# A change to a kernel

A Trainium2 kernel in Tile. Each change is traced through the code before it is run; then its result is given, and at the end why.

## The reference

~~~python
import numpy as np
import jax
import jax.numpy as jnp
def _softmax(x, axis=-1):
    return jax.nn.softmax(x, axis=axis)
def _gelu(x):
    return jax.nn.gelu(x, approximate=True)
def _silu(x):
    return jax.nn.silu(x)
def _sigmoid(x):
    return jax.nn.sigmoid(x)
def _layernorm(x, axis=-1, eps=1e-05):
    m = jnp.mean(x, axis=axis, keepdims=True)
    v = jnp.var(x, axis=axis, keepdims=True)
    return (x - m) / jnp.sqrt(v + eps)
def _scatter_add(tgt, idx, src, axis=0):
    return tgt.at[idx].add(src)
def _segment_sum(src, seg, n):
    return jax.ops.segment_sum(src, seg, n)
kernel_name = 'mk_seq_postln_d1_jaxref_r8_642313'
def setup_inputs(seed: int=0):
    np.random.seed(seed)
    _w = jnp.asarray
    def _L0_attn_setup():
        import jax, jax.numpy as jnp
        import numpy as np
        D_MODEL = 128
        NUM_HEADS = 16
        HEAD_DIM = D_MODEL // NUM_HEADS
        ALPHA = 1.0
        key = jax.random.key(seed)
        ks = jax.random.split(key, 9)
        B, T, D = (2, 256, D_MODEL)
        s = 1.0 / np.sqrt(D)
        inp = {'x': jax.random.normal(ks[0], (B, T, D), dtype=jnp.float32), 'Wq': jax.random.uniform(ks[1], (D, D), jnp.float32, -s, s), 'bq': jax.random.uniform(ks[2], (D,), jnp.float32, -s, s), 'Wk': jax.random.uniform(ks[3], (D, D), jnp.float32, -s, s), 'bk': jax.random.uniform(ks[4], (D,), jnp.float32, -s, s), 'Wv': jax.random.uniform(ks[5], (D, D), jnp.float32, -s, s), 'bv': jax.random.uniform(ks[6], (D,), jnp.float32, -s, s), 'Wo': jax.random.uniform(ks[7], (D, D), jnp.float32, -s, s), 'bo': jax.random.uniform(ks[8], (D,), jnp.float32, -s, s)}
        return inp
    _L0_attn_in = _L0_attn_setup()
    def _L0_ffn_setup():
        import jax, jax.numpy as jnp
        import numpy as np
        D_IN, D_HID = (128, 512)
        def _ternary(key, shape):
            return jax.random.randint(key, shape, -1, 2).astype(jnp.float32)
        def _tlin(x, w, s):
            return jnp.einsum('bsi,oi->bso', x, w) * s
        key = jax.random.key(seed)
        ks = jax.random.split(key, 12)
        inv = lambda fan: 1.0 / np.sqrt(fan).astype(np.float32)
        return {'x': jax.random.normal(ks[0], (4, 256, D_IN), dtype=jnp.float32), 'w1_w': _ternary(ks[1], (D_HID, D_IN)), 'w1_s': jax.random.uniform(ks[2], (D_HID,), dtype=jnp.float32) * inv(D_IN), 'w2_w': _ternary(ks[3], (D_HID, D_IN)), 'w2_s': jax.random.uniform(ks[4], (D_HID,), dtype=jnp.float32) * inv(D_IN), 'h1_w': _ternary(ks[5], (D_HID, D_HID)), 'h1_s': jax.random.uniform(ks[6], (D_HID,), dtype=jnp.float32) * inv(D_HID), 'h2_w': _ternary(ks[7], (D_HID, D_HID)), 'h2_s': jax.random.uniform(ks[8], (D_HID,), dtype=jnp.float32) * inv(D_HID), 'w3_w': _ternary(ks[9], (D_IN, D_HID)), 'w3_s': jax.random.uniform(ks[10], (D_IN,), dtype=jnp.float32) * inv(D_HID)}
    _L0_ffn_in = _L0_ffn_setup()
    _d = {'L0_attn_x': _L0_attn_in['x'], 'L0_attn_Wq': _L0_attn_in['Wq'], 'L0_attn_bq': _L0_attn_in['bq'], 'L0_attn_Wk': _L0_attn_in['Wk'], 'L0_attn_bk': _L0_attn_in['bk'], 'L0_attn_Wv': _L0_attn_in['Wv'], 'L0_attn_bv': _L0_attn_in['bv'], 'L0_attn_Wo': _L0_attn_in['Wo'], 'L0_attn_bo': _L0_attn_in['bo'], 'L0_ffn_w1_w': _L0_ffn_in['w1_w'], 'L0_ffn_w1_s': _L0_ffn_in['w1_s'], 'L0_ffn_w2_w': _L0_ffn_in['w2_w'], 'L0_ffn_w2_s': _L0_ffn_in['w2_s'], 'L0_ffn_h1_w': _L0_ffn_in['h1_w'], 'L0_ffn_h1_s': _L0_ffn_in['h1_s'], 'L0_ffn_h2_w': _L0_ffn_in['h2_w'], 'L0_ffn_h2_s': _L0_ffn_in['h2_s'], 'L0_ffn_w3_w': _L0_ffn_in['w3_w'], 'L0_ffn_w3_s': _L0_ffn_in['w3_s']}
    _x0 = _d['L0_attn_x']
    _d['L0_attn_x'] = jax.random.normal(jax.random.fold_in(jax.random.key(seed), 1), (32, 256, 128), dtype=_x0.dtype)
    del _x0
    return _d
def reference(L0_attn_x, L0_attn_Wq, L0_attn_bq, L0_attn_Wk, L0_attn_bk, L0_attn_Wv, L0_attn_bv, L0_attn_Wo, L0_attn_bo, L0_ffn_w1_w, L0_ffn_w1_s, L0_ffn_w2_w, L0_ffn_w2_s, L0_ffn_h1_w, L0_ffn_h1_s, L0_ffn_h2_w, L0_ffn_h2_s, L0_ffn_w3_w, L0_ffn_w3_s):
    def _L0_attn_ref(x, Wq, bq, Wk, bk, Wv, bv, Wo, bo):
        import jax, jax.numpy as jnp
        import numpy as np
        D_MODEL = 128
        NUM_HEADS = 16
        HEAD_DIM = D_MODEL // NUM_HEADS
        ALPHA = 1.0
        B, T, D = x.shape
        H, hd = (NUM_HEADS, HEAD_DIM)
        def split_heads(y):
            return y.reshape(B, T, H, hd).transpose(0, 2, 1, 3)
        Q = split_heads(x @ Wq.T + bq)
        K = split_heads(x @ Wk.T + bk)
        V = split_heads(x @ Wv.T + bv)
        scores = jnp.einsum('bhid,bhjd->bhij', Q, K) / jnp.sqrt(jnp.float32(hd))
        t = jnp.arange(T)
        delta = t[:, None] - t[None, :]
        causal_mask = delta < 0
        decay = jnp.where(causal_mask, 0.0, -delta.astype(jnp.float32) ** ALPHA)
        scores = jnp.where(causal_mask, -jnp.inf, scores) + decay
        attn = jax.nn.softmax(scores, axis=-1)
        out = jnp.einsum('bhij,bhjd->bhid', attn, V)
        out = out.transpose(0, 2, 1, 3).reshape(B, T, D)
        return out @ Wo.T + bo
    def _L0_ffn_ref(x, w1_w, w1_s, w2_w, w2_s, h1_w, h1_s, h2_w, h2_s, w3_w, w3_s):
        import jax, jax.numpy as jnp
        import numpy as np
        D_IN, D_HID = (128, 512)
        def _ternary(key, shape):
            return jax.random.randint(key, shape, -1, 2).astype(jnp.float32)
        def _tlin(x, w, s):
            return jnp.einsum('bsi,oi->bso', x, w) * s
        h = jax.nn.silu(_tlin(x, w1_w, w1_s)) * _tlin(x, w2_w, w2_s)
        h = jax.nn.gelu(_tlin(h, h1_w, h1_s), approximate=False)
        h = jax.nn.gelu(_tlin(h, h2_w, h2_s), approximate=False)
        return _tlin(h, w3_w, w3_s)
    x = L0_attn_x
    x = _layernorm(x + _L0_attn_ref(x, L0_attn_Wq, L0_attn_bq, L0_attn_Wk, L0_attn_bk, L0_attn_Wv, L0_attn_bv, L0_attn_Wo, L0_attn_bo), axis=-1)
    x = _layernorm(x + _L0_ffn_ref(x, L0_ffn_w1_w, L0_ffn_w1_s, L0_ffn_w2_w, L0_ffn_w2_s, L0_ffn_h1_w, L0_ffn_h1_s, L0_ffn_h2_w, L0_ffn_h2_s, L0_ffn_w3_w, L0_ffn_w3_s), axis=-1)
    return x
_drawn_inputs = setup_inputs
def setup_inputs(seed=0):
    import zlib
    import numpy as np
    out = dict(_drawn_inputs(seed))
    spreads = {}
    factors = {'L0_attn_bq': 8.0,
     'L0_attn_bk': 8.0,
     'L0_ffn_w1_w': 8.0,
     'L0_ffn_w1_s': 8.0,
     'L0_ffn_w2_w': 8.0,
     'L0_ffn_w2_s': 8.0,
     'L0_ffn_h1_w': 8.0,
     'L0_ffn_h1_s': 8.0,
     'L0_ffn_h2_w': 8.0,
     'L0_ffn_h2_s': 8.0,
     'L0_ffn_w3_w': 8.0,
     'L0_ffn_w3_s': 8.0}
    for name, (base, spread) in spreads.items():
        noise = np.random.default_rng([zlib.crc32(name.encode()), seed]).standard_normal(out[name].shape)
        drawn = base * np.exp(spread * noise) if base else spread * noise
        out[name] = jnp.asarray(drawn.astype(out[name].dtype))
    for name, factor in factors.items():
        out[name] = (out[name] * factor).astype(out[name].dtype)
    return out
~~~

## The kernel

This version passes the check below.

~~~python
from contextlib import ExitStack
import concourse.bass as bass
import concourse.tile as tile
from concourse import mybir
from concourse.masks import make_identity
from concourse._compat import with_exitstack
F32 = mybir.dt.float32
F32R = mybir.dt.float32r
BF16 = mybir.dt.bfloat16
AF = mybir.ActivationFunctionType
ALU = mybir.AluOpType
AX = mybir.AxisListType
PSUM = bass.MemoryType.PSUM
P = 128
B, T, D = 32, 256, 128
H, HD = 16, 8
W = 8
EXTRA, ROWS1, ROWS2 = 60, 62, 64
G, C = 4, 4
HID = 512
KC = HID // P
NPAIR = B // 2
TOK = 2 * T
NT = TOK // P
BIG = -(2.0**100)
EPS = 1e-5
@with_exitstack
def tile_attn_ffn(
    ctx: ExitStack,
    tc: tile.TileContext,
    x: bass.AP,
    wqT: bass.AP,
    wkT: bass.AP,
    wvT: bass.AP,
    woT: bass.AP,
    bq: bass.AP,
    bk: bass.AP,
    bv: bass.AP,
    bo: bass.AP,
    w1T: bass.AP,
    w2T: bass.AP,
    h1T: bass.AP,
    h2T: bass.AP,
    w3T: bass.AP,
    s1: bass.AP,
    s2: bass.AP,
    sh1: bass.AP,
    sh2: bass.AP,
    s3: bass.AP,
    out: bass.AP,
):
    nc = tc.nc
    const = ctx.enter_context(tc.tile_pool(name="const", bufs=1))
    xv = x.rearrange("(n t p) d -> n p t d", t=NT, p=P)
    ov = out.rearrange("(n t p) d -> n p t d", t=NT, p=P)
    xpool = ctx.enter_context(tc.tile_pool(name="xin", bufs=4))
    stats = ctx.enter_context(tc.tile_pool(name="stats", bufs=3))
    def load_x(n):
        t = xpool.tile([P, NT, D], F32, name=f"x_{n}", tag="x")
        nc.sync.dma_start(out=t, in_=xv[n])
        return t
    xs = {0: load_x(0)}
    ident = const.tile([P, P], F32, name="ident")
    make_identity(nc, ident)
    ident_b = const.tile([P, P], BF16, name="ident_b")
    nc.vector.tensor_copy(ident_b, ident)
    half = const.tile([P, NT], F32, name="half")
    nc.gpsimd.memset(half, -0.5)
    qs = [const.tile([P, W, TOK], F32R, name=f"qs{i}") for i in range(2)]
    ks = [const.tile([P, W, TOK], F32R, name=f"ks{i}") for i in range(2)]
    for eng, t in ((nc.vector, qs[0]), (nc.gpsimd, ks[0]), (nc.vector, qs[1]), (nc.gpsimd, ks[1])):
        eng.memset(t.bitcast(F32), 0.0)
    wq_sb = const.tile([P, D], F32, name="wq_sb")
    wk_sb = const.tile([P, D], F32, name="wk_sb")
    bq_sb = const.tile([P, 1], F32, name="bq_sb")
    bk_sb = const.tile([P, 1], F32, name="bk_sb")
    wv_sb = const.tile([P, D], F32, name="wv_sb")
    bv_sb = const.tile([P, D], F32, name="bv_sb")
    wo_sb = const.tile([P, D], F32, name="wo_sb")
    bo_sb = const.tile([P, D], F32, name="bo_sb")
    tri_q = const.tile([P, P], BF16, name="tri_q")
    tri_k = const.tile([P, P], BF16, name="tri_k")
    with tc.tile_pool(name="setup", bufs=1) as setup:
        raws = []
        for src, nm in ((wqT, "q"), (wkT, "k")):
            raw = setup.tile([P, D], F32, name=f"raw{nm}")
            nc.scalar.dma_start(out=raw, in_=src)
            raws.append(raw)
        for dst, src in ((bq_sb, bq), (bk_sb, bk)):
            for p in range(2):
                nc.scalar.dma_start(
                    out=dst[64 * p : 64 * p + 64, :],
                    in_=src.rearrange("(f p) d e -> p d e f", p=2)[p],
                )
        nc.scalar.dma_start(out=wv_sb, in_=wvT)
        nc.scalar.dma_start(out=bv_sb, in_=bv.to_broadcast([P, D]))
        nc.scalar.dma_start(out=bo_sb, in_=bo.to_broadcast([P, D]))
        for a in range(G):
            nc.scalar.dma_start(
                out=wo_sb[C * HD * a : C * HD * (a + 1), :],
                in_=woT[:, :, a, :].rearrange("c d o -> (c d) o"),
            )
        for raw, dst in zip(raws, (wq_sb, wk_sb)):
            nc.vector.tensor_copy(
                dst.rearrange("i (p d g) -> i p d g", p=2, g=W),
                raw.rearrange("i (g p d) -> i p d g", p=2, g=W),
            )
        nc.vector.tensor_scalar(wq_sb, wq_sb, HD**-0.5, None, ALU.mult)
        nc.vector.tensor_scalar(bq_sb, bq_sb, HD**-0.5, None, ALU.mult)
        def numbers(rows, step, nm):
            t = setup.tile([rows, TOK], F32, name=nm)
            nc.gpsimd.iota(
                t, pattern=[[0, 2], [step, T]], base=0, channel_multiplier=0,
                allow_small_or_imprecise_dtypes=True,
            )
            return t
        qrows, krows = numbers(2 * W, -1, "minus_i"), numbers(4 * W, 1, "j")
        nc.gpsimd.affine_select(
            out=qrows, in_=qrows, pattern=[[0, TOK]], base=-W, channel_multiplier=1,
            compare_op=ALU.is_ge, fill=1.0,
        )
        nc.gpsimd.affine_select(
            out=krows, in_=krows, pattern=[[0, TOK]], base=W - 1, channel_multiplier=-1,
            compare_op=ALU.is_ge, fill=1.0,
        )
        for i in range(2):
            for p in range(2):
                for dst, rows, k in ((qs[i], qrows, 2), (ks[i], krows, 4)):
                    at = 64 * p + EXTRA
                    nc.sync.dma_start(out=dst[at : at + k, :, :].bitcast(F32), in_=rows)
        zero = setup.tile([P, P], F32, name="zero")
        nc.gpsimd.memset(zero, 0.0)
        for dst, sign, nm in ((tri_q, 1, "q"), (tri_k, -1, "k")):
            tr = setup.tile([P, P], F32, name=f"tr{nm}")
            nc.gpsimd.affine_select(
                out=tr, in_=zero, pattern=[[-sign, P]], base=0, channel_multiplier=sign,
                compare_op=ALU.is_ge, fill=BIG,
            )
            nc.vector.tensor_copy(dst, tr)
    vaug = []
    for i in range(2):
        t = const.tile([P, NT, H, 32], F32, name=f"vaug{i}")
        nc.gpsimd.memset(t, 0.0)
        nc.gpsimd.memset(t[:, :, :, HD : HD + 1], 1.0)
        vaug.append(t)
    w1_sb = const.tile([P, HID], F32, name="w1_sb")
    w2_sb = const.tile([P, HID], F32, name="w2_sb")
    h1_sb = const.tile([P, KC, HID], F32, name="h1_sb")
    h2_sb = const.tile([P, KC, HID], F32, name="h2_sb")
    w3_sb = const.tile([P, KC, D], F32, name="w3_sb")
    s3_sb = const.tile([P, D], F32, name="s3_sb")
    sc = {}
    nc.gpsimd.dma_start(out=w1_sb, in_=w1T)
    nc.gpsimd.dma_start(out=w2_sb, in_=w2T)
    for nm, src in (("s1", s1), ("s2", s2), ("sh1", sh1), ("sh2", sh2)):
        sc[nm] = const.tile([P, KC], F32, name=nm)
        nc.gpsimd.dma_start(out=sc[nm], in_=src)
    nc.gpsimd.dma_start(out=s3_sb, in_=s3.to_broadcast([P, D]))
    nc.gpsimd.dma_start(out=h1_sb, in_=h1T.rearrange("(k p) o -> p k o", p=P))
    nc.gpsimd.dma_start(out=h2_sb, in_=h2T.rearrange("(k p) o -> p k o", p=P))
    nc.gpsimd.dma_start(out=w3_sb, in_=w3T.rearrange("(k p) o -> p k o", p=P))
    for k in range(KC):
        nc.gpsimd.tensor_tensor(w3_sb[:, k, :], w3_sb[:, k, :], s3_sb, ALU.mult)
    def layernorm(y, dst, nm):
        st = stats.tile([P, NT, 6], F32, name=f"st{nm}", tag="st")
        mv = stats.tile([P, NT, 2], F32, name=f"mv{nm}", tag="mv")
        rs = stats.tile([P, NT], F32, name=f"rs{nm}", tag="rs")
        for t in range(NT):
            nc.vector.bn_stats(st[:, t, :], y[:, t, :])
        for t in range(NT):
            nc.vector.bn_aggr(mv[:, t, :], st[:, t, :])
        nc.vector.tensor_scalar(rs, mv[:, :, 1], EPS, None, ALU.add)
        nc.gpsimd.tensor_tensor(rs, rs, half, ALU.pow)
        for t in range(NT):
            nc.vector.tensor_scalar(
                dst[:, t, :], y[:, t, :], mv[:, t, 0:1], rs[:, t : t + 1], ALU.subtract, ALU.mult
            )
    enter = ctx.enter_context
    xtp = enter(tc.tile_pool(name="xtp", bufs=2))
    hlp = enter(tc.tile_pool(name="hlp", bufs=1))
    mp = enter(tc.tile_pool(name="mp", bufs=2))
    ep = enter(tc.tile_pool(name="ep", bufs=6))
    op = enter(tc.tile_pool(name="op", bufs=2))
    yp = enter(tc.tile_pool(name="yp", bufs=2))
    x1p = enter(tc.tile_pool(name="x1p", bufs=3))
    gp = enter(tc.tile_pool(name="gp", bufs=2))
    hp = enter(tc.tile_pool(name="hp", bufs=1))
    ps_s1 = enter(tc.tile_pool(name="ps_s1", bufs=1, space=PSUM))
    ps_s2 = enter(tc.tile_pool(name="ps_s2", bufs=1, space=PSUM))
    ps_w = enter(tc.tile_pool(name="ps_w", bufs=4, space=PSUM))
    def work(nm):
        return ps_w.tile([P, 512], F32, name=nm, tag="work")
    pin = tc.keep_in_program_order
    def mm(*args, **kw):
        return pin(nc.tensor.matmul(*args, **kw))
    def transpose(*args):
        return pin(nc.tensor.transpose(*args))
    def act(*args, **kw):
        return pin(nc.scalar.activation(*args, **kw))
    def act_copy(*args):
        return pin(nc.scalar.copy(*args))
    pairs = {}
    def halves(n, ps, bias, nm):
        hi = hlp.tile([P, TOK], F32R, name=f"{nm}hi_{n}", tag=f"{nm}hi")
        act(hi, ps, AF.Identity, bias=bias)
        lo = hlp.tile([P, TOK], F32R, name=f"{nm}lo_{n}", tag=f"{nm}lo")
        nc.vector.scalar_tensor_tensor(
            lo, ps, bias, hi.bitcast(F32), ALU.add, ALU.subtract
        )
        return hi, lo
    def stack(n):
        for nm, order in (("q", (0, 0, 1, 1)), ("k", (0, 1, 0, 1))):
            for r, part in enumerate(order):
                nc.sync.dma_start(
                    out=pairs[n][nm][r::W, :, :].bitcast(F32),
                    in_=pairs[n][nm + "s"][part].bitcast(F32),
                )
    def project(n):
        xn = xs[n]
        if n + 1 < NPAIR:
            xs[n + 1] = load_x(n + 1)
        pt = work(f"pxT_{n}")
        for t in range(NT):
            transpose(pt[:, t * P : (t + 1) * P], xn[:, t, :], ident)
        xT = xtp.tile([P, TOK], F32, name=f"xT_{n}", tag="xT")
        nc.vector.tensor_copy(xT, pt)
        for t in range(NT):
            nc.gpsimd.tensor_tensor(xn[:, t, :], xn[:, t, :], bo_sb, ALU.add)
        yield
        pq = work(f"pq_{n}")
        mm(pq, lhsT=wq_sb, rhs=xT, start=True, stop=True)
        q = halves(n, pq, bq_sb, "q")
        yield
        pk = work(f"pk_{n}")
        mm(pk, lhsT=wk_sb, rhs=xT, start=True, stop=True)
        k = halves(n, pk, bk_sb, "k")
        m = mp.tile([P, 2, 2, H], F32, name=f"m_{n}", tag="m")
        pairs[n] = dict(
            q=qs[n % 2], k=ks[n % 2], qs=q, ks=k, m=m, xT=xT, xb=xs.pop(n)
        )
    def project_values(n):
        xT, v = pairs[n]["xT"], vaug[n % 2]
        pairs[n]["v"] = v
        pv = work(f"pv_{n}")
        for t in range(NT):
            mm(
                pv[:, t * D : (t + 1) * D], lhsT=xT[:, t * P : (t + 1) * P], rhs=wv_sb,
                start=True, stop=True,
            )
        for t in range(NT):
            nc.vector.tensor_tensor(
                v[:, t, :, 0:HD],
                pv[:, t * D : (t + 1) * D].rearrange("p (h d) -> p h d", d=HD),
                bv_sb.rearrange("p (h d) -> p h d", d=HD),
                ALU.add,
            )
    def mask(s, tri, width):
        mm(
            s, lhsT=ident_b, rhs=tri.unsqueeze(1).to_broadcast([P, width, P]),
            start=False, stop=True,
        )
    def row_maxima(n, i):
        q, k, m = (pairs[n][w] for w in "qkm")
        mv = m.rearrange("i b c (p g) -> i p g b c", p=2)
        a, part = divmod(i, 3)
        if part < 2:
            g = 2 * a + part
            s = ps_s1.tile([P, 2, 2, T], F32, name=f"s1_{n}_{g}", tag="s1")
            for b in range(2):
                for p in range(2):
                    rows = slice(64 * p, 64 * p + ROWS1)
                    mm(
                        s[:, p, b, :], lhsT=q[rows, g, b * T + P : (b + 1) * T],
                        rhs=k[rows, g, b * T : (b + 1) * T], start=(b == 0), stop=False,
                    )
            for p in range(2):
                mask(s[:, p, :, P:T], tri_q, 2)
            nc.vector.tensor_reduce(mv[:, :, g, :, 1], s, AX.X, ALU.max, negate=True)
            return
        s = ps_s1.tile([P, 2, 2, 2, P], F32, name=f"s1_{n}_{a}d", tag="s1")
        for h in range(2):
            for b in range(2):
                for p in range(2):
                    rows = slice(64 * p, 64 * p + ROWS1)
                    i0 = b * T
                    mm(
                        s[:, p, h, b, :], lhsT=q[rows, 2 * a + h, i0 : i0 + P],
                        rhs=k[rows, 2 * a + h, i0 : i0 + P],
                        start=(h == 0 and b == 0), stop=False,
                    )
        for p in range(2):
            mask(s[:, p].rearrange("i h b j -> i (h b) j"), tri_q, 4)
        nc.vector.tensor_reduce(
            mv[:, :, 2 * a : 2 * a + 2, :, 0], s, AX.X, ALU.max, negate=True
        )
    def maxima_to_rows(n):
        q, m = pairs[n]["q"], pairs[n]["m"]
        pm = work(f"pm_{n}")
        for t in range(NT):
            transpose(pm[0:H, t * P : (t + 1) * P], m[:, t // 2, t % 2, :], ident)
        hi = mp.tile([H, TOK], F32R, name=f"mhi_{n}", tag="mhi")
        act_copy(hi, pm[0:H, :])
        lo = mp.tile([H, TOK], F32R, name=f"mlo_{n}", tag="mlo")
        nc.vector.tensor_tensor(lo, pm[0:H, :], hi.bitcast(F32), ALU.subtract)
        for p in range(2):
            for r, part in enumerate((hi, lo)):
                at = 64 * p + ROWS1 + r
                nc.sync.dma_start(
                    out=q[at : at + 1, :, :].bitcast(F32),
                    in_=part[W * p : W * (p + 1), :].bitcast(F32),
                )
    def weigh(n, i):
        q, k = (pairs[n][w] for w in "qk")
        a, part = divmod(i, 3)
        es = pairs[n].setdefault(("e", a), [])
        if part < 2:
            g = 2 * a + part
            s = ps_s2.tile([P, 2, 2, T], F32, name=f"s2_{n}_{g}", tag="s2")
            for b in range(2):
                for p in range(2):
                    rows = slice(64 * p, 64 * p + ROWS2)
                    mm(
                        s[:, p, b, :], lhsT=k[rows, g, b * T : b * T + P],
                        rhs=q[rows, g, b * T : (b + 1) * T], start=(b == 0), stop=False,
                    )
            for p in range(2):
                mask(s[:, p, :, 0:P], tri_k, 2)
            e = ep.tile([P, 2, 2, T], F32, name=f"e_{n}_{g}", tag="e")
        else:
            s = ps_s2.tile([P, 2, 2, 2, P], F32, name=f"s2_{n}_{a}d", tag="s2")
            for h in range(2):
                for b in range(2):
                    for p in range(2):
                        rows = slice(64 * p, 64 * p + ROWS2)
                        j0 = b * T + P
                        mm(
                            s[:, p, h, b, :], lhsT=k[rows, 2 * a + h, j0 : j0 + P],
                            rhs=q[rows, 2 * a + h, j0 : j0 + P],
                            start=(h == 0 and b == 0), stop=False,
                        )
            for p in range(2):
                mask(s[:, p].rearrange("j h b i -> j (h b) i"), tri_k, 4)
            e = ep.tile([P, 2, 2, 2, P], F32, name=f"e_{n}_{a}d", tag="e")
        act(e, s, AF.Exp)
        es.append(e)
    def outputs(n, a):
        v = pairs[n]["v"]
        *first, second = pairs[n][("e", a)]
        pa = work(f"pa_{n}_{a}").rearrange("c (b i) -> c b i", b=2)
        for b in range(2):
            for jc in range(2):
                for c in range(C):
                    h, p = c // 2, c % 2
                    mm(
                        pa[32 * c : 32 * (c + 1), b, jc * P :],
                        lhsT=v[:, 2 * b + jc, C * a + c, :],
                        rhs=second[:, p, h, b, :] if jc else first[h][:, p, b, :],
                        start=(jc == 0), stop=(jc == 1), tile_position=(0, 32 * c),
                    )
            if b == 0:
                yield
        oT = op.tile([P, TOK], F32, name=f"oT_{n}_{a}", tag="oT")
        act_copy(oT, pa.rearrange("c b i -> c (b i)"))
        yield
        if a == 0:
            pairs[n]["on"] = op.tile([P, NT, D], F32, name=f"on_{n}", tag="on", bufs=1)
        on = pairs[n]["on"]
        po = work(f"pt_{n}_{a}").rearrange("i (t c d) -> i t c d", t=NT, c=C)
        for t in range(NT):
            transpose(po[:, t].rearrange("i c d -> i (c d)"), oT[:, t * P : (t + 1) * P], ident)
        rec = mp.tile([P, NT, C, 1], F32, name=f"rec_{n}_{a}", tag="rec")
        nc.vector.reciprocal(rec, po[:, :, :, HD : HD + 1])
        nc.vector.tensor_tensor(
            on[:, :, C * HD * a : C * HD * (a + 1)].rearrange("i t (c d) -> i t c d", d=HD),
            po[:, :, :, 0:HD], rec.to_broadcast([P, NT, C, HD]), ALU.mult,
        )
    def finish(n):
        on = pairs[n]["on"]
        pt = work(f"pon_{n}")
        for t in range(NT):
            transpose(pt[:, t * P : (t + 1) * P], on[:, t, :], ident)
        onT = op.tile([P, TOK], F32, name=f"onT_{n}", tag="onT", bufs=1)
        nc.vector.tensor_copy(onT, pt)
        yield
        po = work(f"po_{n}")
        for t in range(NT):
            mm(
                po[:, t * D : (t + 1) * D], lhsT=onT[:, t * P : (t + 1) * P], rhs=wo_sb,
                start=True, stop=True,
            )
        y = yp.tile([P, NT, D], F32, name=f"y_{n}", tag="y")
        nc.vector.tensor_tensor(
            y, po.rearrange("p (t d) -> p t d", d=D), pairs[n]["xb"], ALU.add
        )
        x1 = x1p.tile([P, NT, D], F32, name=f"x1_{n}", tag="x1")
        layernorm(y, x1, f"a_{n}")
        pairs[n] = dict(x1=x1)
    def turn(n):
        pt = work(f"px1T_{n}")
        for t in range(NT):
            transpose(pt[:, t * P : (t + 1) * P], pairs[n]["x1"][:, t, :], ident)
        x1T = xtp.tile([P, TOK], F32, name=f"x1T_{n}", tag="x1T")
        nc.vector.tensor_copy(x1T, pt)
        pairs[n]["x1T"] = x1T
    def feed(n):
        x1, x1T = pairs[n]["x1"], pairs[n]["x1T"]
        h0 = hp.tile([P, KC, TOK], F32, name=f"h0_{n}", tag="even")
        for o in range(KC):
            cols = slice(o * P, (o + 1) * P)
            pa = work(f"pw1_{n}_{o}")
            mm(pa, lhsT=w1_sb[:, cols], rhs=x1T, start=True, stop=True)
            pb = work(f"pw2_{n}_{o}")
            mm(pb, lhsT=w2_sb[:, cols], rhs=x1T, start=True, stop=True)
            sg = gp.tile([P, TOK], F32, name=f"sg_{n}_{o}", tag="sg")
            act(sg, pa, AF.Silu, scale=sc["s1"][:, o : o + 1])
            nc.vector.scalar_tensor_tensor(
                h0[:, o, :], pb, sc["s2"][:, o : o + 1], sg, ALU.mult, ALU.mult
            )
            yield
        h = h0
        for w, s, nm in ((h1_sb, sc["sh1"], "odd"), (h2_sb, sc["sh2"], "even")):
            got = hp.tile([P, KC, TOK], F32, name=f"h{nm}_{n}", tag=nm)
            for o in range(KC):
                ph = work(f"p{nm}_{n}_{o}")
                for k in range(KC):
                    mm(
                        ph, lhsT=w[:, k, o * P : (o + 1) * P], rhs=h[:, k, :],
                        start=(k == 0), stop=(k == KC - 1),
                    )
                act(got[:, o, :], ph, AF.Gelu, scale=s[:, o : o + 1])
                yield
            h = got
        po = work(f"pw3_{n}").rearrange("p (t d) -> p t d", d=D)
        for t in range(NT):
            for k in range(KC):
                mm(
                    po[:, t, :], lhsT=h[:, k, t * P : (t + 1) * P], rhs=w3_sb[:, k, :],
                    start=(k == 0), stop=(k == KC - 1),
                )
        y = yp.tile([P, NT, D], F32, name=f"y2_{n}", tag="y")
        nc.vector.tensor_tensor(y, po, x1, ALU.add)
        z = yp.tile([P, NT, D], F32, name=f"z_{n}", tag="z")
        layernorm(y, z, f"f_{n}")
        nc.sync.dma_start(out=ov[n], in_=z)
        del pairs[n]
    def run(gen):
        for _ in gen:
            pass
    for n in range(2):
        run(project(n))
        stack(n)
        project_values(n)
    for i in range(3 * G):
        row_maxima(0, i)
    maxima_to_rows(0)
    for n in range(NPAIR):
        side = iter(())
        ahead = project(n + 2) if n + 2 < NPAIR else iter(())
        for i in range(3 * G):
            weigh(n, i)
            if n + 1 < NPAIR:
                row_maxima(n + 1, i)
            next(side, None)
            if i in (5, 7, 9):
                next(ahead, None)
            if i % 3 == 2:
                run(side)
                side = outputs(n, i // 3)
        run(ahead)
        if n + 2 < NPAIR:
            stack(n + 2)
        if n:
            turn(n - 1)
        def rest():
            yield from side
            yield
            if n + 1 < NPAIR:
                maxima_to_rows(n + 1)
                yield
            if n + 2 < NPAIR:
                project_values(n + 2)
                yield
            yield from finish(n)
        due = rest()
        for _ in feed(n - 1) if n else ():
            next(due, None)
        run(due)
    turn(NPAIR - 1)
    run(feed(NPAIR - 1))
def kernel(**inputs):
    import numpy as np
    import concourse.bacc as bacc
    from concourse.bass_utils import run_bass_kernel_spmd as run
    a = {k.split("_", 1)[1]: np.asarray(v) for k, v in inputs.items()}
    def heads(w):
        w = w.reshape(G, C, HD, *w.shape[1:])
        return w.transpose(1, 2, 0, *range(3, w.ndim))
    def scale(s):
        return s.reshape(KC, P).T
    ins = {
        "x": a["attn_x"].reshape(B * T, D),
        "wqT": a["attn_Wq"].T,
        "wkT": a["attn_Wk"].T,
        "wvT": a["attn_Wv"].T,
        "woT": heads(a["attn_Wo"].T),
        "bq": heads(a["attn_bq"]),
        "bk": heads(a["attn_bk"]),
        "bv": a["attn_bv"].reshape(1, D),
        "bo": a["attn_bo"].reshape(1, D),
        "w1T": a["ffn_w1_w"].T,
        "w2T": a["ffn_w2_w"].T,
        "h1T": a["ffn_h1_w"].T,
        "h2T": a["ffn_h2_w"].T,
        "w3T": a["ffn_w3_w"].T,
        "s1": scale(a["ffn_w1_s"]),
        "s2": scale(a["ffn_w2_s"]),
        "sh1": scale(a["ffn_h1_s"]),
        "sh2": scale(a["ffn_h2_s"]),
        "s3": a["ffn_w3_s"].reshape(1, D),
    }
    nc = bacc.Bacc("TRN2", target_bir_lowering=False, num_devices=1)
    arrays, args = {}, []
    for name, v in ins.items():
        v = np.ascontiguousarray(v)
        arrays[f"in_{name}_dram"] = v
        args.append(
            nc.dram_tensor(
                f"in_{name}_dram", v.shape, mybir.dt.from_np(v.dtype), kind="ExternalInput"
            ).ap()
        )
    args.append(nc.dram_tensor("out_dram", (B * T, D), F32, kind="ExternalOutput").ap())
    with tile.TileContext(nc) as tc:
        tile_attn_ffn(tc, *args)
    r = run(nc, [arrays], core_ids=[0])
    return r.results[0]["out_dram"].reshape(B, T, D)
~~~

## The check

Each version is built for the chip and then run in the instruction-level simulator with its race detector on. The run must end, and the outputs must be finite and agree with the reference within bounds. A version can fail by a data race, a semaphore race, a deadlock, NaN or inf, wrong values, a read of memory that it has not written, or a refusal by the build. The simulator fills memory that was never written with NaN and refuses most reads of bytes that still belong to an earlier tile. Tile gives a tile its slot at its first write; tiles of one tag take their slots in the order in which the code first writes them, while other ready work may be reordered; a deadlock over slots is found when the kernel is built.

## Change 1, to the kernel above

~~~diff
--- before.py
+++ after.py
@@ -79,7 +79,6 @@
     wo_sb = const.tile([P, D], F32, name="wo_sb")
     bo_sb = const.tile([P, D], F32, name="bo_sb")
     tri_q = const.tile([P, P], BF16, name="tri_q")
-    tri_k = const.tile([P, P], BF16, name="tri_k")
     with tc.tile_pool(name="setup", bufs=1) as setup:
         raws = []
         for src, nm in ((wqT, "q"), (wkT, "k")):
@@ -130,13 +129,12 @@
                     nc.sync.dma_start(out=dst[at : at + k, :, :].bitcast(F32), in_=rows)
         zero = setup.tile([P, P], F32, name="zero")
         nc.gpsimd.memset(zero, 0.0)
-        for dst, sign, nm in ((tri_q, 1, "q"), (tri_k, -1, "k")):
-            tr = setup.tile([P, P], F32, name=f"tr{nm}")
-            nc.gpsimd.affine_select(
-                out=tr, in_=zero, pattern=[[-sign, P]], base=0, channel_multiplier=sign,
-                compare_op=ALU.is_ge, fill=BIG,
-            )
-            nc.vector.tensor_copy(dst, tr)
+        tr = setup.tile([P, P], F32, name="tr")
+        nc.gpsimd.affine_select(
+            out=tr, in_=zero, pattern=[[-1, P]], base=0, channel_multiplier=1,
+            compare_op=ALU.is_ge, fill=BIG,
+        )
+        nc.vector.tensor_copy(tri_q, tr)
     vaug = []
     for i in range(2):
         t = const.tile([P, NT, H, 32], F32, name=f"vaug{i}")
@@ -254,9 +252,9 @@
                 bv_sb.rearrange("p (h d) -> p h d", d=HD),
                 ALU.add,
             )
-    def mask(s, tri, width):
+    def mask(s, width):
         mm(
-            s, lhsT=ident_b, rhs=tri.unsqueeze(1).to_broadcast([P, width, P]),
+            s, lhsT=ident_b, rhs=tri_q.unsqueeze(1).to_broadcast([P, width, P]),
             start=False, stop=True,
         )
     def row_maxima(n, i):
@@ -274,7 +272,7 @@
                         rhs=k[rows, g, b * T : (b + 1) * T], start=(b == 0), stop=False,
                     )
             for p in range(2):
-                mask(s[:, p, :, P:T], tri_q, 2)
+                mask(s[:, p, :, P:T], 2)
             nc.vector.tensor_reduce(mv[:, :, g, :, 1], s, AX.X, ALU.max, negate=True)
             return
         s = ps_s1.tile([P, 2, 2, 2, P], F32, name=f"s1_{n}_{a}d", tag="s1")
@@ -289,7 +287,7 @@
                         start=(h == 0 and b == 0), stop=False,
                     )
         for p in range(2):
-            mask(s[:, p].rearrange("i h b j -> i (h b) j"), tri_q, 4)
+            mask(s[:, p].rearrange("i h b j -> i (h b) j"), 4)
         nc.vector.tensor_reduce(
             mv[:, :, 2 * a : 2 * a + 2, :, 0], s, AX.X, ALU.max, negate=True
         )
@@ -321,11 +319,10 @@
                     rows = slice(64 * p, 64 * p + ROWS2)
                     mm(
                         s[:, p, b, :], lhsT=k[rows, g, b * T : b * T + P],
-                        rhs=q[rows, g, b * T : (b + 1) * T], start=(b == 0), stop=False,
+                        rhs=q[rows, g, b * T : (b + 1) * T], start=(b == 0), stop=(b == 1),
                     )
-            for p in range(2):
-                mask(s[:, p, :, 0:P], tri_k, 2)
             e = ep.tile([P, 2, 2, T], F32, name=f"e_{n}_{g}", tag="e")
+            on_diagonal = e[:, :, :, 0:P].rearrange("j p b i -> j (p b) i")
         else:
             s = ps_s2.tile([P, 2, 2, 2, P], F32, name=f"s2_{n}_{a}d", tag="s2")
             for h in range(2):
@@ -336,12 +333,15 @@
                         mm(
                             s[:, p, h, b, :], lhsT=k[rows, 2 * a + h, j0 : j0 + P],
                             rhs=q[rows, 2 * a + h, j0 : j0 + P],
-                            start=(h == 0 and b == 0), stop=False,
+                            start=(h == 0 and b == 0), stop=(h == 1 and b == 1),
                         )
-            for p in range(2):
-                mask(s[:, p].rearrange("j h b i -> j (h b) i"), tri_k, 4)
             e = ep.tile([P, 2, 2, 2, P], F32, name=f"e_{n}_{a}d", tag="e")
+            on_diagonal = e.rearrange("j p h b i -> j (p h b) i")
         act(e, s, AF.Exp)
+        nc.gpsimd.affine_select(
+            out=on_diagonal, in_=on_diagonal, pattern=[[0, on_diagonal.shape[1]], [1, P]],
+            base=0, channel_multiplier=-1, compare_op=ALU.is_ge, fill=0.0,
+        )
         es.append(e)
     def outputs(n, a):
         v = pairs[n]["v"]
@@ -403,7 +403,7 @@
         nc.vector.tensor_copy(x1T, pt)
         pairs[n]["x1T"] = x1T
     def feed(n):
-        x1, x1T = pairs[n]["x1"], pairs[n]["x1T"]
+        x1T = pairs[n]["x1T"]
         h0 = hp.tile([P, KC, TOK], F32, name=f"h0_{n}", tag="even")
         for o in range(KC):
             cols = slice(o * P, (o + 1) * P)
@@ -437,8 +437,10 @@
                     po[:, t, :], lhsT=h[:, k, t * P : (t + 1) * P], rhs=w3_sb[:, k, :],
                     start=(k == 0), stop=(k == KC - 1),
                 )
+        pairs[n]["po"] = po
+    def settle(n):
         y = yp.tile([P, NT, D], F32, name=f"y2_{n}", tag="y")
-        nc.vector.tensor_tensor(y, po, x1, ALU.add)
+        nc.vector.tensor_tensor(y, pairs[n]["po"], pairs[n]["x1"], ALU.add)
         z = yp.tile([P, NT, D], F32, name=f"z_{n}", tag="z")
         layernorm(y, z, f"f_{n}")
         nc.sync.dma_start(out=ov[n], in_=z)
@@ -461,6 +463,10 @@
             if n + 1 < NPAIR:
                 row_maxima(n + 1, i)
             next(side, None)
+            if n and i == 8:
+                turn(n - 1)
+            if n > 1 and i == 1:
+                settle(n - 2)
             if i in (5, 7, 9):
                 next(ahead, None)
             if i % 3 == 2:
@@ -469,8 +475,6 @@
         run(ahead)
         if n + 2 < NPAIR:
             stack(n + 2)
-        if n:
-            turn(n - 1)
         def rest():
             yield from side
             yield
@@ -485,8 +489,10 @@
         for _ in feed(n - 1) if n else ():
             next(due, None)
         run(due)
+    settle(NPAIR - 2)
     turn(NPAIR - 1)
     run(feed(NPAIR - 1))
+    settle(NPAIR - 1)
 def kernel(**inputs):
     import numpy as np
     import concourse.bacc as bacc
~~~

### Trace

1. The diff, hunk by hunk.
 - `tri_k` leaves the `const` pool (a `[P, P]` BF16 tile).
 - The setup loop becomes a single `tr` with sign 1, copied into `tri_q`.
 - `mask(s, width)` always uses `tri_q`; both callers in `row_maxima` follow.
 - `weigh`, part < 2: no mask matmul, `stop=(b == 1)`, and a new view `on_diagonal` of `e[:, :, :, 0:P]`.
 - `weigh`, part 2: no mask matmul, `stop=(h == 1 and b == 1)`, and a view of the whole `e`.
 - After `act(e, s, AF.Exp)`, a GpSimd `affine_select` in place on `e`, filling 0.0.
 - `feed` ends by storing `po` (PSUM tag `work`, 4 slots); the new `settle` does the residual, layernorm, store and `del pairs[n]`.
 - The main loop calls `turn(n - 1)` at i == 8 and `settle(n - 2)` at i == 1; the tail calls `settle(14)`, `turn(15)`, `feed(15)`, `settle(15)`.

2. Setup. Does `tri_q` keep its values? Before: sign 1 gave `pattern=[[-1, P]]`, `channel_multiplier=1`. After: the same numbers. Partition minus column >= 0 keeps 0.0, else BIG. `row_maxima` has queries i on partitions and keys j on columns, so j > i is masked as before. The kernel no longer names `tri_k` anywhere. Closed by `nc.vector.tensor_copy(tri_q, tr)`.

3. PSUM groups in `weigh`. For part < 2, `s` is `[P, 2, 2, T]` fp32: one p is 2*256*4 = 2048 bytes, one bank. The b = 0 matmul starts and clears the bank's bits; b = 1 writes other columns without start, so it finds clear bits and overwrites, which is the Trainium skill's first idiom for groups sharing a bank (PSUM). In part 2, one p is 2*2*128*4 = 2048 bytes, started at h = b = 0, and the other three blocks are disjoint columns. No matmul is left that needs accumulation. The stop flag has no effect on the bits per the same page. Sound.

4. `affine_select` geometry. `e` has keys j on partitions and queries i in the last dim. The expression is base 0 + (-1)*j + 1*i >= 0, so i >= j is kept and i < j gets 0.0. Part < 2: `e[:, :, :, 0:P]` has strides p = 512, b = 256, so (p b) merges to step 256, count 4; pattern `[[0, 4], [1, 128]]` agrees with shape `[128, 4, 128]`. Part 2: `(p h b)` is 8 contiguous blocks of 128, pattern `[[0, 8], [1, 128]]`. Keys in part 2 run from P with queries from P, so the local indices compare properly. In the part < 2 tile, queries 128..255 all see keys 0..127 and stay untouched. The operand is SBUF, so the rule that GpSimd has no PSUM access is kept.

5. Order on `e`. ScalarE writes, GpSimd reads and writes, TensorE reads in `outputs` through `pairs[n][("e", a)]`. All three access one tile; Tile derives the waits. Slots: `ep` has 6; group a uses 3, and `outputs(n, a)` is drained by `run(side)` before group a + 2 begins. Closed by `run(side)` at i % 3 == 2.

6. Does the `work` slot held by `po` block anything? In iteration n, `feed(n - 1)` yields 4 + 4 + 4 = 12 times. `rest()` needs: two yields of `outputs(n, 3)`, one after it, one after `maxima_to_rows`, one after `project_values`, one inside `finish`, then ends at the seventh call. So `due` is exhausted before `pw3_{n-1}` is written; `po` is the last work tile of the iteration. In iteration n + 1, i = 0 and i = 1 write only `s1`, `s2` and `e`; the first `outputs` generator is made at i == 2 and `project` advances at i == 5. `settle(n - 1)` at i == 1 therefore comes before the next work tile. No slot cycle.

7. Settle coverage. `feed(0)` runs at n = 1, `settle(0)` at n = 2. A middle trip: n = 8 runs `settle(6)`, fed at n = 7. Last trip: n = 15 runs `settle(13)`, then `feed(14)`; the tail does `settle(14)`, `turn(15)`, `feed(15)`, `settle(15)`. All 16 outputs are stored once. `pairs[n]["x1"]` lives until `del pairs[n]` in `settle`.

8. `x1` slots: `x1_n` is written at the end of iteration n and last read in `settle(n)` at i == 1 of iteration n + 2; `x1_{n+2}` comes later in that iteration. At most two are live against `bufs=3`. `y` (2 slots): `y2_{n-2}` is written and read inside `settle`, `y_n` later in `finish`. Nothing waits on itself.

9. `turn(n - 1)` at i == 8: `x1` of n - 1 was set by `finish(n - 1)` in the previous iteration. It takes one work slot while `outputs` holds at most its own pair; 4 slots suffice. `feed` reads `x1T` afterwards. Closed.

10. Values: what does the Exp now see above the diagonal? Before, `mask(..., tri_k, ...)` added -2^100 there, so Exp gave 0. Now it sees the raw sum. The extra rows: rows 60.. of `qs` hold `-i` for two rows, then ones for the two maxima rows (later overwritten by `maxima_to_rows` with -max). Shapes: `qrows` has 2*W partitions; with `base=-W, channel_multiplier=1`, the first 8 become 1.0 and the next 8 stay -i. `krows` keeps j on the first 8 and gets 1.0 on the next 24. So row 60 gives 1*j, row 61 gives -i*1, rows 62 and 63 give -max hi and lo. The sum is s = qk(i, j) + j - i - max_i.

11. Is max_i large enough to hold that down? The maximum comes from `row_maxima`, still masked: only j <= i. For query i = 0 the only permitted key is 0, so max_0 = qk(0, 0). At j = 127: s = 127 + qk(0, 127) - qk(0, 0).

12. Size of the qk difference. Entries of Wq are uniform in ±1/sqrt(128), so x @ Wq.T has variance near 1/3. `bq` is uniform in ±8/sqrt(128) = ±0.71, variance about 0.17. Each q and k entry has variance about 0.5; eight products over sqrt(8) give a score of standard deviation about 0.5. The difference is of order 1, so s is about 127. fp32 Exp overflows above about 88.7. exp(127) is about 1e55, so the element is +inf.

13. How often? Every diagonal block has pairs with j - i above about 90, in each of 16 heads, 32 batches and both halves; the first `weigh(0, 0)` already meets it, on any schedule. `act(e, s, AF.Exp)` writes +inf into an fp32 SBUF tile.

14. Does the select undo it? `compare_op=ALU.is_ge, fill=0.0` replaces exactly these elements if it selects rather than multiplies, so the final `e` would be finite and the outputs right. The Trainium skill does not say how the select treats inf. Either way +inf has been produced on the way and is read by GpSimd; an arithmetic select would turn it into NaN.

15. Weighing. Slots, groups, geometry and ordering all hold. The only fault is the overflow of Exp above the diagonal, certain on the data, met at the first pair. Whether a non-finite intermediate that is later overwritten stops the run rests on the check; the stated failure is NaN or inf, so the forecast is that the infinity in `e` is caught first, with a pass as the remaining alternative if only outputs are inspected.

Verdict before the run: it produces NaN or inf (chance of passing: 33 in 100).

### Result

The version produced NaN or inf.

~~~text
NonfiniteError: dt.float32@s2_0_0_417_set:[[1024, 128], [1, 1024]]_acted has 3072 nonfinite elements, 2.34375%
~~~

## Trying a fix

Steps 10 to 13 found it: `act(e, s, AF.Exp)` meets raw j - i plus a small difference. The message's 128 by 1024 elements are the first `e`; its 3072 nonfinite ones average 768 per diagonal block, near the 780 pairs with j - i of at least 89. The scores need a cap before Exp.

~~~diff
--- before.py
+++ after.py
@@ -324,4 +324,5 @@
             e = ep.tile([P, 2, 2, T], F32, name=f"e_{n}_{g}", tag="e")
             on_diagonal = e[:, :, :, 0:P].rearrange("j p b i -> j (p b) i")
+            flat = "j p b i -> j (p b i)"
         else:
             s = ps_s2.tile([P, 2, 2, 2, P], F32, name=f"s2_{n}_{a}d", tag="s2")
@@ -338,5 +339,7 @@
             e = ep.tile([P, 2, 2, 2, P], F32, name=f"e_{n}_{a}d", tag="e")
             on_diagonal = e.rearrange("j p h b i -> j (p h b) i")
-        act(e, s, AF.Exp)
+            flat = "j p h b i -> j (p h b i)"
+        nc.vector.tensor_scalar(e.rearrange(flat), s.rearrange(flat), 64.0, None, ALU.min)
+        act(e, e, AF.Exp)
         nc.gpsimd.affine_select(
             out=on_diagonal, in_=on_diagonal, pattern=[[0, on_diagonal.shape[1]], [1, P]],
~~~

Allowed scores have their row's maximum subtracted, so they lie near or below 0 and the cap of 64 leaves them alone. Above the diagonal Exp gives at most about 6e27, finite, and the select overwrites it with 0. VectorE reads one PSUM input and writes fp32 SBUF; no space is added. The slot of `e` is now taken by VectorE, and it waits only on earlier `outputs`. The remaining risk is a second fault in the moved `settle` and `turn`. Chance of passing: 87 in 100.

The patched version passed the check.

The run confirms that capping the scores cures the overflow; the patched version was not run on a chip. The select on GpSimd stays, and the mask matmuls of `weigh` stay dropped. Given up is Exp straight from PSUM: each `e` takes an extra VectorE pass over all of `s`, and Exp waits for it. Only the blocks in `on_diagonal` need the cap, so capping those alone is another place to mend, untested.

## Why change 1 failed

The deciding rule is the check's: an activation result may not be nonfinite, even where a later instruction overwrites it. Before the change, `mask(..., tri_k, ...)` put BIG on every key after its query, so Exp gave 0 there. The maxima, still masked with `tri_q`, bound only allowed scores, not what Exp meets above the diagonal. Whether a chip's select would simply replace the infinity stays open.

The trace in hindsight. The forecast was right. Steps 10 to 13 decided it. Step 10 has a false detail: "rows 60.. of `qs` hold `-i` for two rows, then ones for the two maxima rows". Row 60 of `qs` is 1.0, row 61 is -i, and rows 62 and 63 are zeroed by the memset until `maxima_to_rows`; the ones stand in `ks`. The same step's sum is right. The result settles step 15's doubt whether an intermediate infinity stops the run; it does not settle step 14's question, since the patched version gives the select only finite values. Step 6's "write only `s1`, `s2` and `e`" leaves out `m`, which `row_maxima` also writes; `m` is not a `work` tile, so the step's conclusion stands. The trace named no second fault, and the run of the patched version showed none in the moved `settle` and `turn`.

To carry over. When a causal mask moves from before Exp to after it, compute the largest masked argument with the row maximum taken over allowed keys only, and compare it with about 88.7 in fp32: a later select does not stop the Exp itself from overflowing.
